# A change to a kernel

A Trainium2 kernel in raw Bass. Each change is traced through the code before it is run; then its result is given, and at the end why.

## The inputs

From the reference program:

~~~python
kernel_name = 'mk_flamingo_gated_d1_seqx_r4_d0d2cd'
~~~

The reference program's inputs, by name, type and shape:

~~~text
x: float32 [4, 512, 512]
ctx_512: float32 [4, 512, 128]
g_xattn: float32 [1]
g_ffn: float32 [1]
L0_xattn_W: float32 [1, 256]
L0_xattn_b: float32 [1]
L0_ffn_gate_w: float32 [16, 512]
L0_ffn_gate_up_packed: int32 [16, 64, 768]
L0_ffn_gate_up_scales: float32 [16, 4, 768]
L0_ffn_down_packed: int32 [16, 48, 512]
L0_ffn_down_scales: float32 [16, 3, 512]
L0_ffn_shared_gate_up_packed: int32 [64, 768]
L0_ffn_shared_gate_up_scales: float32 [4, 768]
L0_ffn_shared_down_packed: int32 [48, 512]
L0_ffn_shared_down_scales: float32 [3, 512]
~~~

## The kernel

This version passes the check below. Parts that the changes do not touch are left out, as marked.

~~~python
import math
from contextlib import ExitStack
import concourse.bass as bass
from concourse import mybir
F32, F16 = mybir.dt.float32, mybir.dt.float16
I32, U16 = mybir.dt.int32, mybir.dt.uint16
ALU = mybir.AluOpType
ACT = mybir.ActivationFunctionType
AX = mybir.AxisListType.X
P = 128
LN_EPS = 1e-5
P_ASEM = 0.6
# ... lines 13 to 16 left out
W_SCALE = 2.0 ** 8
R_SCALE = 2.0 ** 6
CODE_SCALE = 2.0 ** 14
SPLITTER = 2.0 ** 15 + 1
def gated_xattn_moe(nc, x, ctx_512, g_xattn, g_ffn, xattn_w, xattn_b, gate_w, gu_packed, gu_scales,
                    dn_packed, dn_scales, sh_gu_packed, sh_gu_scales, sh_dn_packed, sh_dn_scales, out):
    B, S, H = x.shape
    D = ctx_512.shape[2]
    E = gu_packed.shape[0]
    GU = gu_packed.shape[2]
    I = GU // 2
    NT = B * S // P
    TB = S // P
    HC = H // P
    IC = I // P
    GR = H // NIB
    G_GU = gu_scales.shape[1]
    RG = P // NIB
    NE = E + 1
    T = B * S
    ROW = H + E
# ... lines 38 to 40 left out
    assert B == 4
    assert T <= 2048
    assert D == P and H // G_GU == P and I // dn_scales.shape[1] == P and 2 * GR == P
    x_t = x.rearrange("b (i p) h -> b p i h", p=P)
    out_t = out[0:T].rearrange("(b i p) h -> b p i h", b=B, p=P)
    ctx_t = ctx_512.rearrange("b (i p) d -> b p i d", p=P)
    gu_s_dram = nc.dram_tensor("gu_scale_halves", (2, NE, G_GU, GU), F16, kind="Internal").ap()
    rows_dram = nc.dram_tensor("token_rows", (T + P, ROW), F32, kind="Internal").ap()
    dn_s_dram = nc.dram_tensor("dn_scale_halves", (2, NE, IC, H), F16, kind="Internal").ap()
    with ExitStack() as ctx:
# ... lines 51 to 54 left out
        def sem(name):
            return ctx.enter_context(nc.semaphore(name))
        X = sb("X", [P, NT, H], F32)
        xT = sb("xT", [P, NT, 2, HC, P], F16)
        wgu = sb("wgu", [P, 2, 2, HC, GU], F16)
        wdn = sb("wdn", [P, 2, 2, IC, H], F16)
        gu_raw = sb("gu_raw", [P, 2, GU], I32)
        dn_raw = sb("dn_raw", [P, 2, IC, H], I32)
        gu_sc = sb("gu_sc", [P, 2, 2, GU], F16)
        dn_sc = sb("dn_sc", [P, 2, 2, IC, H], F16)
        gu_half = sb("gu_half", [P, GU], U16)
        dq_sign = sb("dq_sign", [P, GU], U16)
        dq_mag = sb("dq_mag", [P, GU], U16)
        dq_code = sb("dq_code", [P, GU], F16)
# ... lines 69 to 78 left out
        ctxs = room_a[:, :].rearrange("p (i d) -> p i d", d=D)
        room_b = sb("room_b", [P, B * S], F32)
        ctxT = room_b[:, :].rearrange("p (b s) -> p b s", b=B)
# ... lines 82 to 116 left out
        r_sum = sb("r_sum", [P, NT], F32)
        tick = sb("tick", [P, 1], F32)
        pool_tick = sb("pool_tick", [P, 1], F32)
        cw = sb("cw", [P, NT, E], F32)
# ... lines 121 to 133 stand in the diff
        place = spare.rearrange("p b h -> p (b h)").bitcast(F16).rearrange("p (q i) -> p q i", i=NT)
        xg = room_b[:, 0:2 * ROW].rearrange("p (b n) -> p b n", b=2)
        at = [2 * ROW]
        def in_room_b(shape, dt):
            n = math.prod(shape[1:])
            piece = room_b[:, at[0]:at[0] + n]
            at[0] += n
            assert at[0] <= B * S
# ... lines 142 to 191 left out
        si_ps = (bank[7], bank[6])
        rt_ps = bank[7]
        xT_ps = bank[7].bitcast(F16)
        ld_const = sem("ld_const")
# ... lines 196 to 201 stand in the diff
        pool_const = sem("pool_const")
        ctxT_ps_ready = sem("ctxT_ps_ready")
        ctxT_ready = sem("ctxT_ready")
        wj_ready = sem("wj_ready")
# ... lines 206 to 218 left out
        xT_ready = sem("xT_ready")
# ... lines 220 to 238 left out
        vs = sem("vector_step")
# ... lines 240 to 262 left out
        block = ctx.enter_context(nc.Block())
        def chunk_h(ap, c):
            return ap.rearrange("p (q c) -> p c q", c=HC)[:, c, :]
        def load_expert(sp, gp, dp, buf, n):
# ... lines 267 to 333 stand in the diff
            sp.dma_start(out[T:T + P, :].rearrange("p (a n) -> p a n", a=4),
                         zeros[:, 0:H // 4].unsqueeze(1).broadcast_to([P, 4, H // 4])).then_inc(st_out, 16)
            sp.wait_ge(cw_ready, 1)
            sp.dma_start(rows_dram[0:T, H:ROW].rearrange("(i p) e -> p i e", p=P), cw[:, :, :])\
                .then_inc(st_cw, 16)
            sp.wait_ge(dq_ready, 1)
            load_expert(sp, gu_packed[1], dn_packed[1], 0, 2)
            for b in range(B):
                sp.wait_ge(acc_done, (b + 1) * TB)
                sp.dma_start(out_t[b], X[:, b * TB:(b + 1) * TB, :]).then_inc(st_out, 16)
            sp.wait_ge(dq_ready, 2)
            load_expert(sp, gu_packed[2], dn_packed[2], 1, 3)
            with sp.Fori(1, E // 2 - 1) as h:
                sp.wait_ge(dq_ready, 2 * h + 1)
                load_expert(sp, gu_packed[2 * h + 1], dn_packed[2 * h + 1], 0, 2 * h + 2)
                sp.wait_ge(dq_ready, 2 * h + 2)
                load_expert(sp, gu_packed[2 * h + 2], dn_packed[2 * h + 2], 1, 2 * h + 3)
            sp.wait_ge(dq_ready, E - 1)
            load_expert(sp, gu_packed[E - 1], dn_packed[E - 1], 0, E)
            sp.wait_ge(st_out, 16 * (B + 1))
        @block.gpsimd
        def _(pool):
# ... lines 356 to 363 left out
            for dst, pattern, base, mult in ((token1[:, :], [[P, NT]], 1, 1), (dump_row[:, :], [[0, 1]], DUMP + 1, 1),
                                             (iota_s[:, :], [[1, SLOTS]], 0, 0),
                                             (before_s[:, :], [[16, SLOTS // 2], [16, 2]], 0, 0)):
                nc.gpsimd.iota(dst, pattern, base=base, channel_multiplier=mult,
# ... lines 368 to 376 left out
            def inverse_std(k, b):
                pool.wait_ge(ve_ready[k], b + 1)
                cols = slice(b * TB, (b + 1) * TB)
                nc.gpsimd.tensor_tensor(rstd[:, k, cols], veps[:, k, cols], mhalf[:, cols], ALU.pow).then_inc(rstd_ready[k], 1)
            def scaled_x(b):
                pool.wait_ge(ln_ready, b + 1)
                for i in range(b * TB, (b + 1) * TB):
                    nc.gpsimd.tensor_scalar(X[:, i, :], X[:, i, :], lnA[:, i:i + 1], lnB[:, i:i + 1],
                                            ALU.mult, ALU.add).then_inc(xmix_ready, 1)
            def norm_factors(b):
                pool.wait_ge(rstd_ready[1], b + 1)
                at = slice(b * TB, (b + 1) * TB)
                nc.gpsimd.tensor_scalar(xs2[:, at], rstd[:, 1, at], X_SCALE, None, ALU.mult).then_inc(xs2_ready, 1)
                nc.gpsimd.tensor_scalar(xm2[:, at], rstd[:, 1, at], -X_SCALE, None, ALU.mult).then_inc(xs2_ready, 1)
                pool.wait_ge(xs2_ready, 3 * b + 2)
                nc.gpsimd.tensor_tensor(xm2[:, at], xm2[:, at], mv2[:, at, 0], ALU.mult).then_inc(xs2_ready, 1)
                pool.wait_ge(xs2_ready, 3 * b + 3)
            def low_x(i):
                pool.wait_ge(xn_ready, i + 1)
                pool.wait_ge(xh_ready, i + 1)
                nc.gpsimd.tensor_tensor(xhl[:, i % ROWS_AHEAD, 1, :], xn[:, i % 2, :], xhl[:, i % ROWS_AHEAD, 0, :],
                                        ALU.subtract).then_inc(xl_ready, 1)
            def low_halves_x(b):
                for i in range(b * TB, (b + 1) * TB):
# ... lines 401 to 427 left out
            def hold_wait():
                nc.gpsimd.tensor_tensor(pool_tick[:, :], ones[:, 0:1], ones[:, 0:1], ALU.mult)
            def gather(s, b):
                if not isinstance(s, int) or s >= 2:
# ... lines 432 to 439 left out
            def add(s, b):
                pool.wait_ge(st_out, 16 * (B + 1))
                if not isinstance(s, int) or s >= 2:
# ... lines 443 to 445 left out
                if isinstance(s, int):
# ... lines 447 to 466 left out
            for k in range(-4, 0):
                add(2 * inner + 4 + k, k % 2)
            for b in range(2):
# ... lines 470 to 475 stand in the diff
            a.dma_start(bias[:, :], xattn_b.unsqueeze(0).broadcast_to([P, 1])).then_inc(ld_const, 16)
# ... lines 477 to 482 stand in the diff
                a.wait_ge(ctxT_ps_ready, b + 1)
                nc.scalar.activation(ctxT[:, b, :], tp_ps[b % 2][:, :], ACT.Copy).then_inc(ctxT_ready, 1)
            def scores(b):
                a.wait_ge(sj_ready, b + 1)
                a.wait_ge(si_ready, b + 1)
                for i in range(b * TB, (b + 1) * TB):
                    nc.scalar.activation(sig[:, i, :], sj_ps[b][:, :], ACT.Sigmoid,
                                         bias=si[:, i:i + 1]).then_inc(sig_ready, 1)
            def high_x(i):
                a.wait_ge(xs2_ready, 3 * (i // TB) + 3)
                if i >= ROWS_AHEAD:
                    a.wait_ge(xT_ps_ready, i - ROWS_AHEAD + 1)
                    a.wait_ge(st_rows[i % ROWS_AHEAD], 16 * (i // ROWS_AHEAD))
                nc.scalar.activation(xhl[:, i % ROWS_AHEAD, 0, :], X[:, i, :], ACT.Identity, scale=xs2[:, i:i + 1],
                                     bias=xm2[:, i:i + 1]).then_inc(xh_ready, 1)
                if i >= 2:
                    a.wait_ge(xl_ready, i - 1)
                nc.scalar.activation(xn[:, i % 2, :], X[:, i, :], ACT.Identity, scale=xs2[:, i:i + 1],
                                     bias=xm2[:, i:i + 1]).then_inc(xn_ready, 1)
# ... lines 502 to 524 stand in the diff
            def gate(s, b):
                a.wait_ge(gu_done, s + 1)
                if not isinstance(s, int) or s >= 2:
                    a.wait_ge(act_done, s - 1)
                nc.scalar.activation(sg[:, b, :], g_ps[b][:, 0:I], ACT.Silu,
                                     scale=1.0 / (X_SCALE * W_SCALE)).then_inc(sg_done, 1)
            def high_halves(s, b):
                a.wait_ge(act_done, s + 1)
                if not isinstance(s, int) or s >= 2:
                    a.wait_ge(at_done, s - 1)
                nc.scalar.activation(acth[:, b, 0, :], act[:, b, :], ACT.Copy).then_inc(ah_done, 1)
            def copy_aT(s, b):
                a.wait_ge(at_done, s + 1)
                if not isinstance(s, int) or s >= 2:
                    a.wait_ge(y_done, s - 1)
                nc.scalar.activation(aT[:, b].rearrange("p a c t -> p (a c t)"), at_ps, ACT.Copy).then_inc(aT_done, 1)
            def take_rows(r, b):
                a.wait_ge(xg_ld[b], 8 * (r - b) + 16)
                if not isinstance(r, int) or r >= 2:
# ... lines 544 to 546 left out
                if not isinstance(r, int) or r >= 2:
                    a.wait_ge(gu_done, NT + r - 1)
                nc.scalar.activation(xTs[:, b, :], xT_ps, ACT.Copy).then_inc(xTs_done, 1)
            def take_y(r, b):
                a.wait_ge(y_done, NT + r + 1)
# ... lines 552 to 562 stand in the diff
                    a.wait_ge(lsub_ready, 1)
                    nc.scalar.activation(r_exp[:, :, :], lg[:, :, :], ACT.Exp, scale=1.0 / (X_SCALE * R_SCALE)).then_inc(exp_ready, 1)
                if i == NT - 1:
                    take_rows(0, 0)
                activate(i, i % 2)
                if 4 <= i < NT // 2:
                    high_x(2 * i)
                if i in WITH_X:
                    copy_xT(2 * i - 1)
                if i == 2:
                    for k in range(TB, 2 * TB):
                        high_x(k)
                if 4 <= i < NT // 2:
                    high_x(2 * i + 1)
# ... lines 577 to 582 left out
            def slot(r, b, rows=True):
# ... lines 584 to 586 left out
                activate(NT + r, b)
                if not isinstance(r, int) or r >= 1:
# ... lines 589 to 599 left out
        def _(v):
            count = [0]
            def step(ins, wait=True):
                count[0] += 1
                ins.then_inc(vs, 1)
                if wait:
# ... lines 606 to 618 stand in the diff
            step(nc.vector.tensor_scalar(dn_shift[:, :], dn_shift[:, :], NIB - 1, 2, ALU.bitwise_and,
                                         ALU.logical_shift_left), wait=False)
            def norm_stats(st, agg, k, b):
                tiles = range(b * TB, (b + 1) * TB)
                for i in tiles:
                    step(nc.vector.bn_stats(st[:, i, :], X[:, i, :]), wait=i == tiles[-1])
                for i in tiles:
                    step(nc.vector.bn_aggr(agg[:, i, :], st[:, i, :]), wait=i == tiles[-1])
                nc.vector.tensor_scalar(veps[:, k, b * TB:(b + 1) * TB], agg[:, b * TB:(b + 1) * TB, 1], LN_EPS, None,
                                        ALU.add).then_inc(ve_ready[k], 1)
            def split_gates():
                step(nc.vector.tensor_scalar(gws[:, :], gws[:, :], R_SCALE, None, ALU.mult))
                step(nc.vector.tensor_copy(gw_hl[:, 0, :], gws[:, :]))
                nc.vector.tensor_tensor(gw_hl[:, 1, :], gws[:, :], gw_hl[:, 0, :], ALU.subtract).then_inc(gw_ready, 1)
                v.wait_ge(tg_ready, 1)
                step(nc.vector.tensor_scalar(tg[:, 2:3], tg[:, 0:1], P_ASEM, None, ALU.mult), wait=False)
                step(nc.vector.tensor_scalar(tg[:, 3:4], tg[:, 0:1], 1.0 - P_ASEM, None, ALU.mult), wait=False)
                step(nc.vector.tensor_scalar(shared_w[:, :], tg[:, 1:2], 1.0 / (X_SCALE * W_SCALE), None, ALU.mult))
            def x_factors(b):
                v.wait_ge(rstd_ready[0], b + 1)
                at = slice(b * TB, (b + 1) * TB)
                step(nc.vector.tensor_scalar(lnA[:, at], rstd[:, 0, at], tg[:, 3:4], None, ALU.mult))
                step(nc.vector.tensor_tensor(lnB[:, at], lnA[:, at], mv[:, at, 0], ALU.mult))
                step(nc.vector.tensor_scalar(lnB[:, at], lnB[:, at], -1.0, None, ALU.mult), wait=False)
                nc.vector.tensor_scalar(lnA[:, at], lnA[:, at], 1.0, None, ALU.add).then_inc(ln_ready, 1)
            def attend(b):
                for i in range(b * TB, (b + 1) * TB):
                    v.wait_ge(xmix_ready, i + 1)
                    v.wait_ge(sig_ready, i + 1)
                    nc.vector.scalar_tensor_tensor(X[:, i, :], sig[:, i, :], tg[:, 2:3], X[:, i, :],
                                                   ALU.mult, ALU.add).then_inc(x1_ready, 1)
            def second_stats(b):
                v.wait_ge(x1_ready, (b + 1) * TB)
                norm_stats(stats2, mv2, 1, b)
            def route():
                v.wait_ge(lgh_ready, 1)
                step(nc.vector.tensor_tensor(lg[:, :, :], lg_ps[:, :].rearrange("p (t k e) -> p t k e", k=2, e=E)[:, :, 0, :],
                                             lgh[:, :, :], ALU.add))
                for i in range(NT):
                    step(nc.vector.max(top8[:, i, :], lg[:, i, :]), wait=(i == NT - 1))
                kth = top8[:, :, TOP_K - 1:TOP_K].broadcast_to([P, NT, E])
                step(nc.vector.tensor_tensor(r_gt[:, :, :], lg[:, :, :], kth, ALU.is_gt), wait=False)
                step(nc.vector.tensor_tensor(r_eq[:, :, :], lg[:, :, :], kth, ALU.is_equal))
                nc.vector.tensor_tensor(lg[:, :, :], lg[:, :, :], top8[:, :, 0:1].broadcast_to([P, NT, E]),
                                        ALU.subtract).then_inc(lsub_ready, 1)
                step(nc.vector.tensor_reduce(r_need[:, :], r_gt[:, :, :], AX, ALU.add), wait=False)
                step(nc.vector.tensor_tensor_scan(r_run[:, :, :].rearrange("p t e -> p (t e)"),
                                                  r_keep[:, :, :].rearrange("p t e -> p (t e)"),
                                                  r_eq[:, :, :].rearrange("p t e -> p (t e)"), 0.0, ALU.mult, ALU.add))
                step(nc.vector.tensor_tensor(r_run[:, :, :], r_run[:, :, :],
                                             r_need[:, :].unsqueeze(2).broadcast_to([P, NT, E]), ALU.add))
                step(nc.vector.scalar_tensor_tensor(r_eq[:, :, :], r_run[:, :, :], float(TOP_K), r_eq[:, :, :], ALU.is_le,
                                                    ALU.mult))
                nc.vector.tensor_tensor(sel, r_gt[:, :, :], r_eq[:, :, :], ALU.add).then_inc(sel_ready, 1)
            def token_weights():
                v.wait_ge(exp_ready, 1)
                v.wait_ge(sel_ready, 1)
                step(nc.vector.tensor_tensor(r_exp[:, :, :], r_exp[:, :, :], sel, ALU.mult))
                step(nc.vector.tensor_reduce(r_sum[:, :], r_exp[:, :, :], AX, ALU.add))
                step(nc.vector.reciprocal(r_sum[:, :], r_sum[:, :]))
                step(nc.vector.tensor_scalar(r_sum[:, :], r_sum[:, :], shared_w[:, 0:1], None, ALU.mult))
                nc.vector.tensor_tensor(cw[:, :, :], r_exp[:, :, :], r_sum[:, :].unsqueeze(2).broadcast_to([P, NT, E]),
                                        ALU.mult).then_inc(cw_ready, 1)
            def ranks():
                v.wait_ge(count_ready, 1)
                step(nc.vector.tensor_tensor_scan(r_run[:, :, :].rearrange("p e i -> p (e i)"),
                                                  r_keep[:, :, :].rearrange("p e i -> p (e i)"),
                                                  rt_ps[:, NT * E:2 * NT * E], 0.0, ALU.mult, ALU.add))
                step(nc.vector.tensor_tensor(rank, r_run[:, :, :],
                                             rt_ps[:, 0:NT * E].rearrange("p (e i) -> p e i", i=NT), ALU.add))
            def positions():
                step(nc.vector.tensor_scalar(start_f[:, :], first_f[:, :], float(P), 1.0, ALU.mult, ALU.add))
                step(nc.vector.tensor_tensor(rank, rank, start_f[:, :].unsqueeze(2).broadcast_to([P, E, NT]), ALU.add))
                step(nc.vector.tensor_tensor(g_pos, rank.rearrange("p e i -> p i e"), sel, ALU.mult))
# ... lines 693 to 699 left out
            def tables():
# ... lines 701 to 703 left out
                step(nc.vector.tensor_tensor_scan(cum_f[:, :], ones[:, 0:E], tiles_f[:, :], 0.0, ALU.mult, ALU.add))
                step(nc.vector.tensor_tensor(first_f[:, :], cum_f[:, :], tiles_f[:, :], ALU.subtract))
            def last_tables():
# ... lines 707 to 711 left out
                step(nc.vector.tensor_scalar(pairs_i[:, :], odd_f[:, :], 0.5, -2.0, ALU.mult, ALU.add), wait=False)
                step(nc.vector.scalar_tensor_tensor(first_tiles_i[:, :], first_f[:, :], float(TILES_ROOM), tiles_f[:, :],
                                                    ALU.mult, ALU.add))
            def slot_tables(part):
                by_expert = [P, SLOTS, E]
                if part == 0:
                    step(nc.vector.tensor_tensor(slot_ge, iota_s[:, :].unsqueeze(2).broadcast_to(by_expert),
                                                 cum_f[:, :].unsqueeze(1).broadcast_to(by_expert), ALU.is_ge))
                else:
# ... lines 721 to 723 left out
                    step(nc.vector.tensor_tensor(first_of_expert[:, 1:], slot_f[:, 1:], slot_f[:, :-1], ALU.subtract))
                    step(nc.vector.tensor_tensor(first_of_expert[:, :], first_of_expert[:, :], before_s[:, :], ALU.mult))
                    step(nc.vector.tensor_scalar(others_i[:, :], first_of_expert[:, :], 16.0, None, ALU.max))
                    nc.vector.memset(tick[:, 0:1], 0.0).then_inc(route_ready, 1)
            def lists():
# ... lines 729 to 731 left out
                step(nc.vector.scalar_tensor_tensor(tokf, tok0, dump_row[:, 0:1], ps, ALU.mult, ALU.add))
                step(nc.vector.tensor_scalar(tok, tokf, -1.0, None, ALU.add))
                nc.vector.memset(tick[:, 0:1], 0.0).then_inc(route_ready, 1)
            PARTS = HC
            COLS = IC * H // PARTS
            G_STEPS, D_STEPS = 6, 5
            N_STEPS = 1 + PARTS * (G_STEPS + D_STEPS)
            def end_of(n):
                return (n + 1) * N_STEPS + (0 if isinstance(n, int) and n == E else 1)
            def dequant(n, buf, g, d, fill=None, free=None):
                if isinstance(n, int) and n == 0:
                    done = 1 + g * G_STEPS if d is None else 1 + PARTS * G_STEPS + d * D_STEPS
                elif d is None:
                    done = n * N_STEPS + 1
                elif g is None:
                    done = end_of(n) - D_STEPS
                else:
                    done = n * N_STEPS + 1 + G_STEPS + d * (G_STEPS + D_STEPS)
                at = [0]
                def link(ins, wait=True):
                    at[0] += 1
                    ins.then_inc(dqs, 1)
                    if wait:
                        v.wait_ge(dqs, done + at[0])
                v.wait_ge(dqs, done)
# ... lines 757 to 769 left out
                if d is not None:
                    cols = slice(d * COLS, (d + 1) * COLS) if isinstance(d, int) else bass.ds(d * COLS, COLS)
                    raw = dn_raw[:, buf].rearrange("p t n -> p (t n)")[:, cols]
# ... lines 773 to 780 left out
                if g is not None:
                    link(nc.vector.tensor_scalar(dq_code[:, :], dq_mag[:, :].bitcast(F16), CODE_SCALE, None, ALU.mult),
                         wait=d is None)
                if d is not None:
                    link(nc.vector.tensor_scalar(dn_code[:, 0:COLS],
                                                 dn_bits[:, 0:COLS].bitcast(F16).rearrange("p (n f) -> p n f", f=2)[:, :, 1],
                                                 CODE_SCALE, None, ALU.mult))
                if g is not None:
                    for hl in range(2):
                        link(nc.vector.tensor_tensor(wgu[:, buf, hl, c, :], dq_code[:, :], gu_sc[:, buf, hl, :], ALU.mult),
                             wait=False)
                if d is not None:
                    if free is not None:
                        v.wait_ge(y_done, free)
                    for hl in range(2):
                        link(nc.vector.tensor_tensor(wdn[:, buf, hl].rearrange("p t n -> p (t n)")[:, cols],
                                                     dn_code[:, 0:COLS],
                                                     dn_sc[:, buf, hl].rearrange("p t n -> p (t n)")[:, cols], ALU.mult),
                             wait=False)
                assert at[0] == (g is not None) * G_STEPS + (d is not None) * D_STEPS
# ... lines 801 to 807 stand in the diff
                v.wait_ge(dqs, n * N_STEPS + 1 + G_STEPS + (PARTS - 1) * (G_STEPS + D_STEPS))
                nc.vector.memset(tick[:, 0:1], 0.0).then_inc(dqg_ready, 1)
                if not isinstance(n, int) or n < E:
                    take_words(n + 1, 1 - buf)
# ... lines 812 to 814 left out
            def first_stats(b):
                v.wait_ge(ld_x[b], 16)
                norm_stats(stats, mv, 0, b)
            def row_scores(b):
# ... lines 819 to 840 stand in the diff
                v.wait_ge(sg_done, s + 1)
                nc.vector.scalar_tensor_tensor(act[:, b, :], gu_ps[:, 2 + b, 0:I], weight, sg[:, b, :], ALU.mult,
                                               ALU.mult).then_inc(act_done, 1)
            def low_halves(s, b):
                v.wait_ge(ah_done, s + 1)
                nc.vector.tensor_tensor(acth[:, b, 1, :], act[:, b, :], acth[:, b, 0, :], ALU.subtract).then_inc(al_done, 1)
            def add_y(i):
                v.wait_ge(y_done, i + 1)
                nc.vector.scalar_tensor_tensor(X[:, i, :], y_ps[0][:, :], 1.0 / W_SCALE, X[:, i, :], ALU.mult,
# ... lines 850 to 855 stand in the diff
                else:
                    end_gate_up(1, 1)
                    dequant(1, 1, None, PARTS - 1)
                    end_dequant(1)
                    dequant(2, 0, 0, None)
            def mark(j):
# ... lines 862 to 868 left out
                step(nc.vector.tensor_tensor(values[:, j % 2], pos_slot[:, j, :].unsqueeze(1).broadcast_to(by_slot),
                                             slot_place[:, :, :], ALU.is_equal), wait=False)
                nc.vector.tensor_tensor(onehot[:, j % 2], pos_row[:, j, :].unsqueeze(1).broadcast_to([P, P, NT]), place,
                                        ALU.is_equal).then_inc(onehot_ready, 1)
                v.wait_ge(vs, count[0])
                nc.vector.tensor_tensor(values[:, j % 2], token1[:, :].unsqueeze(1).broadcast_to(by_slot), values[:, j % 2],
# ... lines 875 to 880 stand in the diff
                    x_factors(2)
                    x_factors(3)
                    attend(2)
                    second_stats(2)
# ... lines 885 to 895 left out
                if i == 9:
                    route()
# ... lines 898 to 908 left out
                if i == NT - 2:
                    last_tables()
                    slot_tables(0)
# ... lines 912 to 927 stand in the diff
            for i in range(2, NT):
                activations(i, i % 2, shared_w[:, 0:1])
                add_y(i - 1)
# ... lines 931 to 939 left out
            def expert(e, buf_next, add_last=False):
# ... lines 941 to 951 left out
                dequant(n, buf_next, 1, 0, fill=lambda: low_halves(first + NT, first % 2), free=first + NT)
                if add_last:
                    add_y(NT - 1)
                for k in range(1, PARTS - 1):
                    with v.If(tiles > k):
                        head(first + k, e)
                        dequant(n, buf_next, k + 1, k, fill=lambda: low_halves(first + k + NT, (first + k) % 2))
                    with v.Else():
                        dequant(n, buf_next, k + 1, k)
                end_gate_up(n, buf_next)
                with v.If(tiles > PARTS - 1):
                    routed_slot(first + PARTS - 1, e)
                dequant(n, buf_next, None, PARTS - 1)
                end_dequant(n)
                with v.If(tiles > PARTS):
                    with v.Fori(PARTS, tiles) as k:
                        routed_slot(first + k, e)
                if not isinstance(e, int) or e < E - 2:
                    dequant(n + 1, 1 - buf_next, 0, None)
# ... lines 971 to 979 left out
        def _(pe):
            pe.wait_ge(pool_const, POOL_CONST)
            def transpose_ctx(b):
                pe.wait_ge(ld_ctx[b], 16)
                if b >= 2:
                    pe.wait_ge(ctxT_ready, b - 1)
                for t in range(TB):
                    mm = nc.tensor.transpose(tp_ps[b % 2][:, t * P:(t + 1) * P], ctxs[:, b * TB + t, :], id32[:, :])
                mm.then_inc(ctxT_ps_ready, 1)
            def score_parts(b):
                pe.wait_ge(ctxT_ready, b + 1)
                if b >= 2:
                    pe.wait_ge(si_ready, b - 1)
                for t in range(TB):
                    i = b * TB + t
                    mm = nc.tensor.matmul(si_ps[b % 2][:, i:i + 1], ctxT[:, b, t * P:(t + 1) * P], wij[:, 0:1], start=True,
                                          stop=True)
# ... lines 997 to 1011 stand in the diff
                for c in range(HC):
                    mm = nc.tensor.transpose(dst[:, c * E:(c + 1) * E], chunk_h(gw_hl[:, hl, :], c), id16[0:E, 0:E])
                mm.then_inc(gwT_ps_ready, 1)
            pe.wait_ge(gwT_ready, 2)
            def transpose_x(i):
                pe.wait_ge(xl_ready, i + 1)
                if i >= 1:
                    pe.wait_ge(xT_ready, i)
                for k in range(2 * HC):
                    mm = nc.tensor.transpose(xT_ps[:, k * P:(k + 1) * P], chunk_h(xhl[:, i % ROWS_AHEAD, k // HC, :], k % HC), id16[:, :])
                mm.then_inc(xT_ps_ready, 1)
            def route(i):
                pe.wait_ge(xT_ready, i + 1)
                for k in range(2 * HC):
                    mm = nc.tensor.matmul(lg_ps[:, i * 2 * E:(i + 1) * 2 * E], xT[:, i, k // HC, k % HC, :], gwT[:, k % HC, :],
                                          start=(k == 0), stop=(k == 2 * HC - 1))
                mm.then_inc(lg_ps_ready, 1)
            def gate_up(s, b, x, w, half):
                if half == 0 and (not isinstance(s, int) or s >= 2):
                    pe.wait_ge(act_done, s - 1)
                for c in range(half * HC // 2, (half + 1) * HC // 2):
# ... lines 1033 to 1037 left out
                if half == 1:
                    mm.then_inc(gu_done, 1)
            def transpose_act(s, b):
                pe.wait_ge(ah_done, s + 1)
                pe.wait_ge(al_done, s + 1)
                if not isinstance(s, int) or s >= 1:
                    pe.wait_ge(aT_done, s)
                for hl in range(2):
                    for t in range(IC):
                        k = hl * IC + t
                        mm = nc.tensor.transpose(at_ps[:, k * P:(k + 1) * P], acth[:, b, hl, t * P:(t + 1) * P], id16[:, :])
                mm.then_inc(at_done, 1)
            def down(s, b, w):
                pe.wait_ge(aT_done, s + 1)
                shared = isinstance(s, int) and s < NT
                if isinstance(s, int) and 1 <= s <= NT:
                    pe.wait_ge(acc_done, s)
                elif not isinstance(s, int) or s >= NT + 2:
# ... lines 1056 to 1063 left out
            def transpose_rows(r, b):
                pe.wait_ge(xg_ld[b], 8 * (r - b) + 16)
                if not isinstance(r, int) or r >= 1:
# ... lines 1067 to 1071 left out
            def count():
# ... lines 1073 to 1076 left out
            def list_tokens(j):
                pe.wait_ge(onehot_ready, j + 1)
                pe.wait_ge(values_ready, j + 1)
                for i in range(NT):
                    mm = nc.tensor.matmul(rt_ps[:, 0:SLOTS], onehot[:, j % 2, :, i], values[:, j % 2, :, i],
# ... lines 1082 to 1099 stand in the diff
                shared_gate_up(i, 0)
                if i == 2:
# ... lines 1102 to 1110 stand in the diff
                if i == NT - 1:
# ... lines 1112 to 1117 stand in the diff
                    route(2 * i - 2)
                if i == 10:
                    count()
# ... lines 1121 to 1125 left out
            def slot(r, b, rows=True):
# ... lines 1127 to 1138 left out
                if isinstance(r, int) and r == 0:
# ... lines 1140 to 1173 left out
~~~

## The check

Each version is built for the chip and then run in the instruction-level simulator with its race detector on. The run must end, and the outputs must be finite and agree with the reference within bounds. A version can fail by a data race, a semaphore race, a deadlock, NaN or inf, wrong values, a read of memory that it has not written, or a refusal by the build. The simulator fills memory that was never written with NaN and refuses most reads of bytes that still belong to an earlier tile.

## Change 1, to the kernel above

~~~diff
--- before.py
+++ after.py
@@ -121,13 +121,13 @@
         shared_w = sb("shared_w", [P, 1], F32)
         zeros = sb("zeros", [P, ROW // 4], F32)
         SC_SH, SD_SH = G_GU * GU // P, IC * H // P
-        sc_cut = [0, SC_SH, SC_SH * NE, SC_SH * NE + SD_SH, (SC_SH + SD_SH) * NE]
+        sc_cut = [0, SC_SH, SC_SH + SD_SH, SC_SH * NE + SD_SH, (SC_SH + SD_SH) * NE]
         SCW = sc_cut[-1]
         sc_room = wgu[:, 1].rearrange("p a c n -> p (a c n)")
         sc_all = sc_room[:, 0:2 * SCW].bitcast(F32)
         sc_top = sc_room[:, 2 * SCW:4 * SCW].bitcast(F32)
         sc_rest = sc_room[:, 4 * SCW:6 * SCW].bitcast(F32)
-        sc_h = sc_room[:, 4 * SCW:6 * SCW].rearrange("p (a n) -> p a n", a=2)
+        sc_h = sc_room[:, 6 * SCW:8 * SCW].rearrange("p (a n) -> p a n", a=2)
         onehot = room_a[:, :].bitcast(F16).rearrange("p (b q i) -> p b q i", b=2, i=NT)
         values = mix_room[:, 1:3].rearrange("p k b h -> p (k b h)").bitcast(F16)[:, 0:2 * SLOTS * NT]\
             .rearrange("p (b s i) -> p b s i", b=2, i=NT)
@@ -196,6 +196,9 @@
         ld_x = [sem(f"ld_x{b}") for b in range(B)]
         ld_ctx = [sem(f"ld_ctx{b}") for b in range(B)]
         ld_sc = sem("ld_sc")
+        ld_sc_sh = sem("ld_sc_sh")
+        ld_first = sem("ld_first")
+        split_ready = sem("split_ready")
         st_sc_sh = sem("st_sc_sh")
         st_sc = sem("st_sc")
         ld_w = [sem("ld_w0"), sem("ld_w1")]
@@ -267,67 +270,79 @@
             load_words(sp, gp, dp, buf)
             load_scales(sp, buf, n)
         def load_words(sp, gp, dp, buf):
+            load_gate_words(sp, gp, buf, ld_w[buf])
+            load_down_words(sp, dp, buf)
+        def load_gate_words(sp, gp, buf, landed):
             for f in range(2):
                 sp.dma_start(gu_raw[f:P:2, buf, :].bitcast(U16)[:, 0:2 * GU - f], gp.bitcast(U16)[:, f:])\
-                    .then_inc(ld_w[buf], 16)
+                    .then_inc(landed, 16)
+        def load_down_words(sp, dp, buf):
             for t in range(IC):
                 sp.dma_start(dn_raw[:, buf, t, :],
                              dp[t * RG:(t + 1) * RG].unsqueeze(1).broadcast_to([RG, NIB, H])).then_inc(ld_w[buf], 16)
         def load_scales(sp, buf, n):
+            load_gate_scales(sp, buf, n, ld_w[buf])
+            load_down_scales(sp, buf, n)
+        def load_gate_scales(sp, buf, n, landed):
             for hl in range(2):
                 sp.dma_start(gu_sc[:, buf, hl, :],
-                             gu_s_dram[hl, n].unsqueeze(1).broadcast_to([G_GU, P // G_GU, GU])).then_inc(ld_w[buf], 16)
+                             gu_s_dram[hl, n].unsqueeze(1).broadcast_to([G_GU, P // G_GU, GU])).then_inc(landed, 16)
+        def load_down_scales(sp, buf, n):
             for hl in range(2):
                 sp.dma_start(dn_sc[:, buf, hl, :, :],
                              dn_s_dram[hl, n].unsqueeze(0).broadcast_to([P, IC, H])).then_inc(ld_w[buf], 16)
         LOADS = 2 + 2 + IC + 2
-        def loaded(n):
-            return 16 * LOADS * (n // 2 + 1)
+        FIRST_LOADS = 4
+        def loaded(n, buf):
+            return 16 * LOADS * (n // 2 + 1) - (16 * FIRST_LOADS if buf == 0 else 0)
         POOL_CONST = 15
-        LEAD = 64
+        LEAD = 58
         lead = sb("lead", [P, LEAD], F16)
         WITH_X = range(3, NT // 2 + 1)
-        SPLIT_STEPS = 5
         @block.sync
         def _(sp):
             def columns(k):
                 return slice(sc_cut[k], sc_cut[k + 1])
             def spread(ap, k):
                 return ap.rearrange("(p n) -> p n", n=sc_cut[k + 1] - sc_cut[k])
-            for k, ap in enumerate((sh_gu_scales.rearrange("g n -> (g n)"), gu_scales.rearrange("e g n -> (e g n)"),
-                                    sh_dn_scales.rearrange("g n -> (g n)"), dn_scales.rearrange("e g n -> (e g n)"))):
-                sp.dma_start(sc_all[:, columns(k)], spread(ap, k)).then_inc(ld_sc, 16)
-            def load_ctx(b):
-                sp.dma_start(ctxs[:, b * TB:(b + 1) * TB, :], ctx_t[b]).then_inc(ld_ctx[b], 16)
+            def load_scale_columns(k, ap, landed):
+                sp.dma_start(sc_all[:, columns(k)], spread(ap, k)).then_inc(landed, 16)
             def load_x(b):
                 sp.dma_start(X[:, b * TB:(b + 1) * TB, :], x_t[b]).then_inc(ld_x[b], 16)
-            load_ctx(0)
-            load_x(0)
-            for b in range(1, B):
-                load_ctx(b)
-            load_x(1)
-            sp.wait_ge(vs, SPLIT_STEPS)
-            for part, done in ((0, st_sc_sh), (1, st_sc)):
-                for k, dram in ((part, gu_s_dram), (2 + part, dn_s_dram)):
+            def store_scale_halves(part, done):
+                for k, dram in ((2 * part, gu_s_dram), (2 * part + 1, dn_s_dram)):
                     for hl in range(2):
                         flat = dram[hl, part:1 + part * E].rearrange("e g n -> (e g n)")
                         sp.dma_start(spread(flat, k), sc_h[:, hl, columns(k)]).then_inc(done, 16)
-                if part == 0:
-                    load_words(sp, sh_gu_packed, sh_dn_packed, 0)
-            sp.wait_ge(st_sc_sh, 64)
-            load_scales(sp, 0, 0)
-            sp.wait_ge(ld_w[0], 16 * LOADS)
-            for b in range(2, B):
-                load_x(b)
-            load_words(sp, gu_packed[0], dn_packed[0], 1)
-            sp.wait_ge(st_sc, 64)
-            load_scales(sp, 1, 1)
-            for i in range(NT):
+            def store_rows(i):
                 sp.wait_ge(xh_ready, i + 1)
                 sp.wait_ge(xl_ready, i + 1)
                 sp.dma_start(rows_dram[i * P:(i + 1) * P, 0:H],
                              xhl[:, i % ROWS_AHEAD].rearrange("p a h -> p (a h)").bitcast(F32))\
                     .then_inc(st_rows[i % ROWS_AHEAD], 16)
+            load_scale_columns(0, sh_gu_scales.rearrange("g n -> (g n)"), ld_sc_sh)
+            load_scale_columns(1, sh_dn_scales.rearrange("g n -> (g n)"), ld_sc_sh)
+            load_gate_words(sp, sh_gu_packed, 0, ld_first)
+            sp.wait_ge(split_ready, 1)
+            store_scale_halves(0, st_sc_sh)
+            sp.wait_ge(st_sc_sh, 64)
+            load_gate_scales(sp, 0, 0, ld_first)
+            load_down_words(sp, sh_dn_packed, 0)
+            load_down_scales(sp, 0, 0)
+            load_x(1)
+            load_scale_columns(2, gu_scales.rearrange("e g n -> (e g n)"), ld_sc)
+            load_scale_columns(3, dn_scales.rearrange("e g n -> (e g n)"), ld_sc)
+            for b in range(2, B):
+                load_x(b)
+            load_words(sp, gu_packed[0], dn_packed[0], 1)
+            for i in range(TB):
+                store_rows(i)
+            sp.wait_ge(split_ready, 2)
+            store_scale_halves(1, st_sc)
+            sp.wait_ge(st_sc, 64)
+            load_scales(sp, 1, 1)
+            for i in range(TB, NT):
+                store_rows(i)
             sp.wait_ge(pool_const, POOL_CONST)
             sp.dma_start(rows_dram[T:T + P, :].rearrange("p (a n) -> p a n", a=4),
                          zeros[:, :].unsqueeze(1).broadcast_to([P, 4, ROW // 4])).then_inc(rows_zero, 16)
@@ -470,6 +485,10 @@
                 pool.wait_ge(added[b], 16 * inner + 32)
         @block.scalar
         def _(a):
+            def load_ctx(b):
+                a.dma_start(ctxs[:, b * TB:(b + 1) * TB, :], ctx_t[b]).then_inc(ld_ctx[b], 16)
+            load_ctx(0)
+            a.dma_start(X[:, 0:TB, :], x_t[0]).then_inc(ld_x[0], 16)
             for k in range(2):
                 a.dma_start(wij[:, k:k + 1], xattn_w.rearrange("o (k p) -> k p o", p=P)[k],
                              allow_slow_non_contiguous=True).then_inc(ld_const, 16)
@@ -477,6 +496,8 @@
             a.dma_start(gates[:, 0:1], g_xattn.unsqueeze(0).broadcast_to([P, 1])).then_inc(ld_const, 16)
             a.dma_start(gates[:, 1:2], g_ffn.unsqueeze(0).broadcast_to([P, 1])).then_inc(ld_const, 16)
             a.dma_start(gws[:, :], gate_w).then_inc(ld_const, 16)
+            for b in range(1, B):
+                load_ctx(b)
             a.wait_ge(ld_const, 16 * 6)
             nc.scalar.activation(tg[:, 0:2], gates[:, :], ACT.Tanh).then_inc(tg_ready, 1)
             def copy_ctxT(b):
@@ -502,23 +523,25 @@
             def copy_xT(i):
                 a.wait_ge(xT_ps_ready, i + 1)
                 nc.scalar.activation(xT[:, i].rearrange("p a c t -> p (a c t)"), xT_ps, ACT.Copy).then_inc(xT_ready, 1)
-            for b in range(B - 1):
-                copy_ctxT(b)
+            copy_ctxT(0)
+            copy_ctxT(1)
             scores(0)
-            copy_ctxT(B - 1)
+            copy_ctxT(2)
             scores(1)
+            copy_ctxT(3)
+            scores(2)
+            scores(3)
             for hl in range(2):
                 a.wait_ge(gwT_ps_ready, hl + 1)
                 nc.scalar.activation(gwT[:, :, hl * E:(hl + 1) * E],
                                      tp_ps[hl][:, 0:HC * E // 2].bitcast(F16).rearrange("p (c e) -> p c e", e=E),
                                      ACT.Copy).then_inc(gwT_ready, 1)
-            scores(2)
-            scores(3)
-            for i in range(TB):
-                high_x(i)
-                if i:
-                    copy_xT(i - 1)
-            copy_xT(TB - 1)
+            high_x(0)
+            high_x(1)
+            copy_xT(0)
+            high_x(2)
+            copy_xT(1)
+            high_x(3)
             def activate(s, b):
                 gate(s, b)
                 high_halves(s, b)
@@ -552,11 +575,14 @@
                 if not isinstance(r, int) or r >= 2:
                     a.wait_ge(added[b], 8 * (r - b))
                 nc.scalar.activation(y_sb[:, b, :], y_ps[b][:, :], ACT.Copy, scale=1.0 / W_SCALE).then_inc(yev_done, 1)
-            for i in range(2):
-                activate(i, i)
+            activate(0, 0)
+            copy_xT(2)
+            activate(1, 1)
             copy_aT(0, 0)
             for i in range(2, NT):
                 copy_aT(i - 1, (i - 1) % 2)
+                if i == 2:
+                    copy_xT(3)
                 if i in WITH_X:
                     copy_xT(2 * i - 2)
                 if i == 11:
@@ -606,13 +632,15 @@
                     v.wait_ge(vs, count[0])
             for k in range(LEAD):
                 nc.vector.memset(lead[:, k:k + 1], 0.0)
-            v.wait_ge(ld_sc, 64)
-            step(nc.vector.tensor_scalar(sc_top, sc_all, SPLITTER, None, ALU.mult))
-            step(nc.vector.tensor_tensor(sc_rest, sc_top, sc_all, ALU.subtract))
-            step(nc.vector.tensor_tensor(sc_top, sc_top, sc_rest, ALU.subtract))
-            step(nc.vector.tensor_scalar(sc_h[:, 0, :], sc_top, W_SCALE, None, ALU.mult))
-            step(nc.vector.scalar_tensor_tensor(sc_h[:, 1, :], sc_all, W_SCALE, sc_h[:, 0, :], ALU.mult, ALU.subtract))
-            assert count[0] == SPLIT_STEPS
+            def split_scales(at):
+                step(nc.vector.tensor_scalar(sc_top[:, at], sc_all[:, at], SPLITTER, None, ALU.mult))
+                step(nc.vector.tensor_tensor(sc_rest[:, at], sc_top[:, at], sc_all[:, at], ALU.subtract))
+                step(nc.vector.tensor_tensor(sc_top[:, at], sc_top[:, at], sc_rest[:, at], ALU.subtract))
+                step(nc.vector.tensor_scalar(sc_h[:, 0, at], sc_top[:, at], W_SCALE, None, ALU.mult))
+                nc.vector.scalar_tensor_tensor(sc_h[:, 1, at], sc_all[:, at], W_SCALE, sc_h[:, 0, at], ALU.mult,
+                                               ALU.subtract).then_inc(split_ready, 1)
+            v.wait_ge(ld_sc_sh, 32)
+            split_scales(slice(0, sc_cut[2]))
             v.wait_ge(ld_const, 16 * 6)
             v.wait_ge(pool_const, POOL_CONST)
             nc.vector.tensor_scalar(wj_all[:, :], ones[:, :], wij[:, 1:2], None, ALU.mult).then_inc(wj_ready, 1)
@@ -801,7 +829,10 @@
             def take_words(n, buf):
                 if not isinstance(n, int) or n:
                     v.wait_ge(dqs, n * N_STEPS + 1 - D_STEPS - 1)
-                v.wait_ge(ld_w[buf], loaded(n))
+                if isinstance(n, int) and n == 0:
+                    v.wait_ge(ld_first, 16 * FIRST_LOADS)
+                else:
+                    v.wait_ge(ld_w[buf], loaded(n, buf))
                 words = gu_raw[:, buf, :].bitcast(U16).rearrange("p (n f) -> p n f", f=2)
                 nc.vector.tensor_copy(gu_half[:, :], words[:, :, 0]).then_inc(dqs, 1)
             def end_gate_up(n, buf):
@@ -819,22 +850,22 @@
                 v.wait_ge(si_ps_ready, b + 1)
                 at = slice(b * TB, (b + 1) * TB)
                 nc.vector.tensor_scalar(si[:, at], si_ps[b % 2][:, at], bias[:, 0:1], None, ALU.add).then_inc(si_ready, 1)
+            split_gates()
             first_stats(0)
             row_scores(0)
-            split_gates()
             x_factors(0)
-            first_stats(1)
+            take_words(0, 0)
+            dequant(0, 0, 0, None)
             row_scores(1)
             attend(0)
-            x_factors(1)
             row_scores(2)
             second_stats(0)
             row_scores(3)
-            take_words(0, 0)
-            for k in range(PARTS):
+            for k in range(1, PARTS):
                 dequant(0, 0, k, None)
             v.wait_ge(dqs, 1 + PARTS * G_STEPS)
             nc.vector.memset(tick[:, 0:1], 0.0).then_inc(dqg_ready, 1)
+            first_stats(1)
             def activations(s, b, weight):
                 if not isinstance(s, int) or s >= 2:
                     v.wait_ge(at_done, s - 1)
@@ -850,6 +881,7 @@
                                                ALU.add).then_inc(acc_done, 1)
             def first_weights(k):
                 if k == 0:
+                    take_words(1, 1)
                     dequant(1, 1, 0, None)
                 elif k < PARTS:
                     dequant(1, 1, k, k - 1)
@@ -875,6 +907,8 @@
                                         ALU.mult).then_inc(values_ready, 1)
             def after_shared_slot(i):
                 if i == 2:
+                    v.wait_ge(ld_sc, 32)
+                    split_scales(slice(sc_cut[2], SCW))
                     first_stats(2)
                     first_stats(3)
                 if i == 3:
@@ -912,16 +946,18 @@
                     slot_tables(1)
                 if i == NT - 1:
                     first_weights(PARTS)
+            v.wait_ge(ld_w[0], loaded(0, 0))
             for d in range(PARTS):
                 if d % 2 == 0:
                     dequant(0, 0, None, d)
+                    if d == 0:
+                        x_factors(1)
                 else:
                     dequant(0, 0, None, d)
                     activations(d // 2, d // 2, shared_w[:, 0:1])
                     low_halves(d // 2, d // 2)
             v.wait_ge(dqs, 1 + PARTS * (G_STEPS + D_STEPS))
             nc.vector.memset(tick[:, 0:1], 0.0).then_inc(dq_ready, 1)
-            take_words(1, 1)
             attend(1)
             add_y(0)
             second_stats(1)
@@ -997,15 +1033,12 @@
                 mm.then_inc(si_ps_ready, 1)
                 nc.tensor.matmul(sj_ps[b][:, :], wj_all[:, :], ctxT[:, b, :], start=True, stop=True).then_inc(sj_ready, 1)
             transpose_ctx(0)
-            transpose_ctx(1)
             pe.wait_ge(wj_ready, 1)
             pe.wait_ge(ld_const, 16 * 6)
             score_parts(0)
-            transpose_ctx(2)
-            score_parts(1)
-            transpose_ctx(3)
-            score_parts(2)
-            score_parts(3)
+            for b in range(1, B):
+                transpose_ctx(b)
+                score_parts(b)
             pe.wait_ge(gw_ready, 1)
             for hl in range(2):
                 dst = tp_ps[hl][:, 0:HC * E // 2].bitcast(F16)
@@ -1082,18 +1115,21 @@
                                           start=(j == 0 and i == 0), stop=(j == TOP_K - 1 and i == NT - 1))
                 mm.then_inc(list_ready, 1)
             def shared_gate_up(i, half):
+                if half == 0:
+                    pe.wait_ge(xT_ready, i + 1)
                 gate_up(i, i % 2, lambda k: xT[:, i, k // HC, k % HC, :], 0, half)
             pe.wait_ge(si_ready, B)
-            for i in range(TB):
-                transpose_x(i)
-                if i:
-                    route(i - 1)
+            transpose_x(0)
             pe.wait_ge(sig_ready, NT)
             pe.wait_ge(dqg_ready, 1)
-            for i in range(2):
-                for half in range(2):
-                    shared_gate_up(i, half)
-            route(TB - 1)
+            shared_gate_up(0, 0)
+            transpose_x(1)
+            route(0)
+            shared_gate_up(0, 1)
+            shared_gate_up(1, 0)
+            transpose_x(2)
+            route(1)
+            shared_gate_up(1, 1)
             transpose_act(0, 0)
             for i in range(2, NT):
                 b = i % 2
@@ -1102,9 +1138,12 @@
                     pe.wait_ge(dq_ready, 1)
                     down(0, 0, 0)
                 transpose_act(i - 1, 1 - b)
+                if i == 2:
+                    transpose_x(3)
+                    route(2)
+                if i in WITH_X and i > 3:
+                    transpose_x(2 * i - 2)
                 if i in WITH_X:
-                    transpose_x(2 * i - 2)
-                if i in WITH_X and i > 3:
                     route(2 * i - 3)
                 if i == 9:
                     route(NT - 1)
@@ -1112,6 +1151,8 @@
                     pe.wait_ge(route_ready, 1)
                     transpose_rows(0, 0)
                 shared_gate_up(i, 1)
+                if i == 3:
+                    transpose_x(2 * i - 2)
                 down(i - 1, 1 - b, 0)
                 if i in WITH_X:
                     transpose_x(2 * i - 1)
~~~

### Trace

1. The hunks in order.
- Scales: `sc_cut` reordered (shared gate-up, shared down, routed gate-up, routed down); `sc_h` moves from `4*SCW:6*SCW` to `6*SCW:8*SCW` of `wgu[:, 1]`.
- Semaphores `ld_sc_sh`, `ld_first`, `split_ready` are added.
- Sync: loads split into gate and down parts; `loaded(n, buf)` subtracts `16 * FIRST_LOADS` on buffer 0; the queue is reordered; `LEAD` becomes 58.
- Scalar: issues the ctx loads and x block 0; reorders `copy_ctxT`, `scores`, `high_x`, `copy_xT`.
- Vector: the split is done in two parts; `split_gates`, `take_words`, `first_stats(1)`, `x_factors(1)` move; `take_words(1, 1)` goes into `first_weights(0)`.
- Tensor: ctx, `transpose_x`, `route` and `shared_gate_up` are interleaved; a new `xT_ready` wait appears.

2. Do the new cuts fit the DRAM slices? Part 0 uses k=0 (width SC_SH) and k=1 (SD_SH), against `dram[hl, 0:1]`. Part 1 uses k=2, width SC_SH·NE+SD_SH−SC_SH−SD_SH = SC_SH·E, and k=3, width SD_SH·(NE−1) = SD_SH·E, against `1:1+E`. They fit.

3. Does `8*SCW` fit `wgu[:, 1]`? The asserts with G_GU = HC give SCW = NE(HC·GU + IC·H)/P. With H=P·HC and IC=GU/(2P), that is NE·GU·HC·1.5/128. Eight times it is NE·GU·HC·12/128, against a room of 2·HC·GU, so NE ≤ 21 is needed. `rt_ps[:, NT * E:2 * NT * E]` lies in one 512-float bank; with TB=4 and NT=16 that means E ≤ 16 and NE ≤ 17. The view fits.

4. Is the split ordered? The first part waits `ld_sc_sh` 32 from two DMAs. Four `step`s each wait on `vs`; the fifth increments `split_ready`. Sync waits 1 before reading `sc_h`. The second part waits `ld_sc` 32 and touches columns from `sc_cut[2]` only, disjoint from the first; sync waits 2. The Trainium skill's DMA page says only the full count proves landing, and every wait here asks for the full total.

5. Can `dequant(1, 1, 0, None)` overwrite `wgu[:, 1]` while the stores still read `sc_h`? `take_words(1, 1)` waits `ld_w[1]` at 16·LOADS, which includes `load_scales(sp, 1, 1)`, issued after `sp.wait_ge(st_sc, 64)`. Part 0's stores were waited by `st_sc_sh` earlier on the same queue. Closed by that chain.

6. Counts for buffer 0. `ld_first` gets 2 word and 2 scale DMAs, 64 = 16·FIRST_LOADS. `ld_w[0]` gets IC+2 DMAs first, which is LOADS−4, matching `loaded(0, 0)`. For n=2, sixteen times LOADS more follows, and `loaded(2, 0)` = 32·LOADS−64. Sync loads n=2 only after `dq_ready` 1, so no foreign increment can meet the first wait. Buffer 1 keeps its old sums.

7. `dqs` values, PARTS = HC = 4 (2·GR=P and y in one bank are consistent with H=512). `take_words(0, 0)` makes 1; gate parts use done = 1, 7, 13, 19; end 25. Down parts 25, 30, 35, 40; end 45 = N_STEPS. `take_words(1, 1)` waits 40 and makes 46, and `dequant(1, 1, 0, None)` asks `n * N_STEPS + 1` = 46. The interval between them contains no other `dqs` increment in print.

8. Start-up on tensor, scalar, vector. Tensor: ctx 0, parts 0, ctx 1, parts 1, ctx 2 (`ctxT_ready` 1), parts 2 (`si_ready` 1), ctx 3, parts 3 (`si_ready` 2). Scalar `copy_ctxT(1)` precedes `scores(0)` and needs only ctx 1. Vector `attend(0)` needs `sig_ready` 4, from `scores(0)`, whose `si_ready` 1 was made by `row_scores(0)`. `row_scores(1)` lies after `dequant(0, 0, 0, None)`, whose `ld_first` depends on sync and `split_ready` 1 alone. No cycle. The gate-weight transposes reuse `tp_ps` after `score_parts(3)` has waited `ctxT_ready` 4, so both readers are finished.

9. Bank 7: `transpose_x(0)` overwrites `si_ps[0]` after `pe.wait_ge(si_ready, B)`, so Vector's reads are over. The gate-up banks are still entered after `sig_ready` NT. Two-byte transposes clear written bits only in their own bank; the open gate-up group spans transposes and routes to the separately named `xT_ps` and `lg_ps`. The loop printed before the change has the same interleaving; where `lg_ps` and `g_ps` lie is left out.

10. Preamble by hand. Scalar: high 0, high 1, copy 0, high 2, copy 1, high 3, activate 0, copy 2, activate 1, `copy_aT(0)`. Tensor: x 0, gate-up (0,0), x 1 (`xT_ready` 1), route 0, (0,1), (1,0) needing `xT_ready` 2, x 2, route 1, (1,1), `transpose_act(0)`. `gu_done` 1 for activate 0 precedes x 2, while copy 2 asks `xT_ps_ready` 3, which needs nothing from activate 0. No cycle.

11. Trip i=2: gate-up (2,0) wants `xT_ready` 3, given by copy 2; then `down(0)`, `transpose_act(1)`, x 3, route 2. Scalar does `copy_aT(1)`, copy 3. Trip i=3: gate-up wants 4; route 3; (3,1); x 4; `down(2)` wants `aT_done` 3, which Scalar made before copy 4; x 5 wants `xT_ready` 5. Trip i=4: x 6 (`xT_ready` 6 from copy 5), route 5, x 7, route 6. Trip i=8: x 14, x 15, routes 13 and 14. i=9 does route 15. Each tile is routed once.

12. Does sync stall? It does `store_rows(0..3)`, then `split_ready` 2, from Vector's i=2 slot. That slot needs activations 2 and tensor trip 2. Scalar's `activate(2)` precedes `high_x(4)`, so a row-slot wait for rows 4 and later cannot hold it back. `ld_sc` was issued before the stores. No cycle.

13. Does the moved `x_factors(1)` stall Pool? `scaled_x(1)` may precede `norm_factors(0)`, holding `high_x(0)` and so `gu_done` 1. But `x_factors(1)` runs at d=0, before `activations(0)` at d=1, and its `rstd_ready[0]` 2 follows `first_stats(1)`, placed before the loop. So that order is safe. Pool's call order is in left-out lines; a Pool queue that did `inverse_std(0, 1)` before `scaled_x(0)` would block `attend(0)`. Nothing printed shows that.

14. X block 0 now comes on the scalar queue; `first_stats(0)` waits `ld_x[0]` 16, and later readers follow through `ve_ready` and `ln_ready`. `ld_const` still totals six DMAs. `x_factors(0)` reads `tg` after `split_gates`, which waits on `vs`.

15. Weighing: no printed line yields a fault. The riskiest new access is the late use of `wgu[:, 1]` as scale room, closed by `sp.wait_ge(st_sc, 64)` ahead of `load_scales(sp, 1, 1)`. The remaining doubt is a deadlock through Pool's unseen order. The forecast is a pass.

Verdict before the run: it passes the check (chance of passing: 80 in 100).

### Result

The version passed the check. It also gave the right result on a Trainium2 chip.

## Why change 1 passed

A near version produced NaN or inf:

~~~text
NonfiniteError: xT has 253 nan elements, 1.544189453125%
~~~

From that version to this one:

~~~diff
--- before.py
+++ after.py
@@ -297,5 +297,5 @@
             return 16 * LOADS * (n // 2 + 1) - (16 * FIRST_LOADS if buf == 0 else 0)
         POOL_CONST = 15
-        LEAD = 64
+        LEAD = 58
         lead = sb("lead", [P, LEAD], F16)
         WITH_X = range(3, NT // 2 + 1)
@@ -882,4 +882,5 @@
             def first_weights(k):
                 if k == 0:
+                    take_words(1, 1)
                     dequant(1, 1, 0, None)
                 elif k < PARTS:
@@ -958,5 +959,4 @@
             v.wait_ge(dqs, 1 + PARTS * (G_STEPS + D_STEPS))
             nc.vector.memset(tick[:, 0:1], 0.0).then_inc(dq_ready, 1)
-            take_words(1, 1)
             attend(1)
             add_y(0)
@@ -1116,4 +1116,6 @@
                 mm.then_inc(list_ready, 1)
             def shared_gate_up(i, half):
+                if half == 0:
+                    pe.wait_ge(xT_ready, i + 1)
                 gate_up(i, i % 2, lambda k: xT[:, i, k // HC, k % HC, :], 0, half)
             pe.wait_ge(si_ready, B)
~~~

The easiest place to break is the first read of `xT` by the gate-up matmuls. Before the change, `transpose_x(3)` waited `xT_ready` 3 before any gate-up, and `route(TB - 1)` waited 4 before trip 2, so tiles 0 to 3 had been copied. The new order issues `shared_gate_up(0, 0)` straight after `transpose_x(0)`; `sig_ready` NT and `dqg_ready` 1 say nothing about `copy_xT(0)`. What keeps it right is `pe.wait_ge(xT_ready, i + 1)` under `if half == 0`.

The near version lacks that wait. It also calls `take_words(1, 1)` ahead of the slot that makes `split_ready` 2, which the full `ld_w[1]` total needs; that is a deadlock of its own, not the NaN that the message reports. There (0,0) has no order with copy 0. Gate-up (1,0) follows only `route(0)` (value 1, needs 2), (2,0) only `route(1)` (2, needs 3), and (3,0) only `route(2)` (3, needs 4). From tile 4 on, `transpose_x(5)` already waits for 5.

The message names `xT`, and 253 of 16384 elements is exactly its 1.544189453125%, the size of one [128, 128] operand. The early reader is likely gate-up (0,0); the message names neither the instruction nor the tile, and does not show why only 253 elements are NaN. The rule comes from the code and a skill page: engines run in parallel and only a semaphore orders Scalar's copy before Tensor's read.

The trace in hindsight. The forecast was right. Steps 10 and 11 decided it: they carry the new `xT_ready` wait through gate-up with values 2, 3 and 4, and show that it closes no cycle. They treat it only as a possible stall, never asking what (0,0) would read without it, and step 15 names the scale room as the riskiest access instead. Step 9 left the bank of `lg_ps` and `g_ps` open and step 13 the Pool call order, both in left-out lines. Step 5 did not ask whether the unprinted call of `first_weights(0)` comes after the second `split_scales`. The run settles these for the simulator: it ended with right values. The chip run gave the right result too.

To carry over. When transposes are interleaved with the matmuls that use them, check that each matmul group waits for the copy of its own tile, because an old order may have rested on a later tile's wait that has moved.
